# A change to a kernel

A Trainium2 kernel in raw Bass. Each change is traced through the code before it is run; then its result is given, and at the end why.

## The inputs

From the reference program:

~~~python
kernel_name = 'mk_gnn_resnorm_d4_gnn_r64_590b6a'
~~~

The reference program's inputs, by name, type and shape:

~~~text
x: float32 [50000, 256]
src: int32 [25000]
dst: int32 [25000]
edge_type_16: int32 [25000]
edge_type_24: int32 [25000]
edge_weight: float32 [25000]
L0_gnn_W: float32 [256, 512]
L0_gnn_gamma: float32 [256]
L0_gnn_beta: float32 [256]
L1_gnn_W1: float32 [16, 64, 4, 4]
L1_gnn_root1: float32 [256, 256]
L1_gnn_bias1: float32 [256]
L1_gnn_W2: float32 [16, 64, 4, 4]
L1_gnn_root2: float32 [256, 256]
L1_gnn_bias2: float32 [256]
L2_gnn_relation_emb: float32 [24, 256]
L2_gnn_fc_w: float32 [256, 512]
L2_gnn_fc_b: float32 [256]
L3_gnn_W1: float32 [256, 256]
L3_gnn_b1: float32 [256]
L3_gnn_W2: float32 [256, 256]
L3_gnn_b2: float32 [256]
~~~

## The kernel

This version passes the check below. Parts that the changes do not touch are left out, as marked.

~~~python
from contextlib import ExitStack
import math
import numpy as np
import concourse.bass as bass
from concourse import mybir
F32 = mybir.dt.float32
BF16 = mybir.dt.bfloat16
F16 = mybir.dt.float16
I32 = mybir.dt.int32
ALU = mybir.AluOpType
ACT = mybir.ActivationFunctionType
AX = mybir.AxisListType
P = 128
N_NODES, D, N_EDGES = 50000, 256, 25000
# ... lines 15 to 17 left out
HOP, OCT = 16, 8
ALL_ROWS = ROWS + HOP * P
# ... lines 20 to 23 left out
MAX_ITEMS = MAIN + 2 * (N_EDGES // (P + 1))
ITEM_CHUNKS = -(-(MAX_ITEMS + 3 * RING) // P)
ITEMS = ITEM_CHUNKS * P
R1, R2 = 16, 24
ROW = D + 2 * R2
# ... lines 29 to 40 left out
HOPS_FIXED = -(-TILES // HOP) - 1
OCTETS_FIXED = HOPS_FIXED * 2
LATER = -(-MAX_ITEMS // RING) * RING + 3 * RING - OCTETS_FIXED * OCT
LANDINGS = 3
# ... lines 45 to 50 left out
LOAD, STORE, LAST = range(3)
# ... lines 52 to 66 left out
        self.kind = sb("rel_kind", [1, CHUNKS], I32)
# ... lines 68 to 70 left out
        self.places = sb("places", [EP, 2, EC], I32)
class Phase:
# ... lines 73 to 83 left out
    def sb(self, name, shape, dt):
        return self.ctx.enter_context(self.nc.sbuf_tensor(f"{self.name}_{name}", shape, dt))
    def ps(self, name, shape, dt=F32):
        return self.ctx.enter_context(self.nc.psum_tensor(f"{self.name}_ps_{name}", shape, dt))
    def __exit__(self, *error):
        if error[0] is None:
# ... lines 90 to 92 left out
            for first, end in zip(firsts, ends):
                self.nc.gpsimd.sem_clear(range(first, end))
# ... lines 95 to 97 left out
    def __init__(self, sb, name, size=CHUNK_SLOTS * D):
        self.rows = sb(f"landing_{name}", [P, size], F32)
    def slots(self, count, width=D):
# ... lines 101 to 105 left out
def move_tiles(sp, graph, s, tiles, source, result, target, later=(), lead=0):
    streams = [(tiles, source, s["in_x"], s[s["x_done"]], lead)] + list(later)
# ... lines 108 to 117 left out
    rows = rows_of("store", LOAD, 0)
# ... lines 119 to 124 left out
    for stream in streams:
        for ahead in range(0, stream[4], RING):
            rows = rows_of("store", LOAD, ahead + RING)
            for k in range(min(RING, stream[4] - ahead)):
                load(stream, rows[k], k, ahead + k + 1)
    with sp.Fori(0, groups) as g:
        rows = rows_of("store", STORE, g * RING)
        next_rows = {n: rows_of(n, LOAD, (g + 1) * RING + n) for n in leads}
        for k in range(RING):
# ... lines 134 to 139 left out
            sp.dma_start(target[bass.ds(rows[k], P), :], result[:, k, :]).then_inc(s["stored"][k], 16)
# ... lines 141 to 149 left out
def gather_rows(pool, graph, s, index, gathered, source, extra=0, field=OTHER, count=N_NODES, between=None, wide=False, clear=False):
# ... lines 151 to 161 left out
        both = slice(slot, slot + 2)
# ... lines 163 to 190 left out
def ring_sems(ph, x_done, g_done="g_done", residual=False):
    s = {k: ph.sem(k) for k in ("zeroed", "out_ready", "passed", "index_copied")}
    s["in_x"] = [ph.sem(f"in_x{k}") for k in range(RING)]
    s["in_g"] = [ph.pool_dma_sem(f"in_g{k}") for k in range(PAIRS)]
    s["stored"] = [ph.sem(f"stored{k}") for k in range(RING)]
    if residual:
        s["in_res"] = [ph.sem(f"in_res{k}") for k in range(RING)]
# ... lines 198 to 200 left out
class Chain:
    def __init__(self, eng, sem):
        self.eng, self.sem, self.count = eng, sem, 0
    def step(self, instruction):
        self.count += 1
        instruction.then_inc(self.sem, 1)
        self.eng.wait_ge(self.sem, self.count)
# ... lines 208 to 237 left out
        self.before = sb("before", [P, P], BF16)
        self.not_before = sb("not_before", [P, P], BF16)
def make_constants(nc, c):
    with Phase(nc, "const") as ph:
        made, numbered, spared = ph.sem("made"), ph.sem("numbered"), ph.sem("spared")
        with nc.Block() as block:
# ... lines 244 to 250 left out
            def _(pool):
# ... lines 252 to 266 left out
                chain.step(pool.affine_select(out=c.before[:], in_=c.before[:], compare_op=ALU.is_ge, fill=1.0,
                                              base=0, pattern=[[-1, P]], channel_multiplier=1))
                chain.step(pool.affine_select(out=c.not_before[:], in_=c.not_before[:], compare_op=ALU.is_ge,
                                              fill=0.0, base=0, pattern=[[-1, P]], channel_multiplier=1))
class Tables:
# ... lines 272 to 276 left out
        self.base, self.end, self.tmp, self.tmp2, self.main, self.tile = (
            ph.sb(k, [P, ITEM_CHUNKS], F32) for k in ("base", "end", "tmp", "tmp2", "main", "tile"))
        self.junk = junk
        self.gi = ph.sb("gi", [P, 2], I32)
    def make(self, dve, c, graphs, chain):
# ... lines 282 to 286 left out
        for o in range(2):
# ... lines 288 to 294 left out
            mixed = slice(whole, whole + 1)
# ... lines 296 to 342 left out
def sort_edges(nc, c, arrays, graphs, relations, edges, item_records, item_rows, w, parts, a):
    src, dst, kind16, kind24, weight = arrays
    BATCH, WIDTH, JUNKS = 7, TILES + 1, 4
# ... lines 346 to 348 left out
    with Phase(nc, "sort") as ph:
# ... lines 350 to 370 left out
        def part_of(t, first, *shape):
            size = math.prod(shape)
            assert first + size <= RELATIONS * EC
            return t[:, first:first + size].rearrange("p (a b) -> p a b", b=shape[-1])
# ... lines 375 to 398 left out
        s_tab, s_rows, s_table = ph.sem("tab"), ph.sem("rows"), ph.sem("table")
# ... lines 400 to 403 left out
        with nc.Block() as block:
            @block.sync
            def _(sp):
# ... lines 407 to 412 left out
                loads = load_weights(nc, sp, s_weights, w, parts, a)
# ... lines 414 to 416 left out
                sp.wait_ge(s_weights, loads * 16)
            @block.vector
            def _(dve):
# ... lines 420 to 472 left out
                def find_rank(column):
                    for o in range(2):
# ... lines 475 to 477 left out
                        width = WIDTH + column
# ... lines 479 to 505 left out
                    chain.step(dve.scalar_tensor_tensor(b["count"][:], b["seed"][:], 2.0, b["seed"][:], ALU.is_ge, ALU.mult))
                    chain.step(dve.tensor_tensor_scan(b["end"][:], c.ones_row[:], b["count"][:], float(MAIN), ALU.mult, ALU.add))
                    chain.step(dve.tensor_tensor(b["base"][:], b["end"][:], b["count"][:], ALU.subtract))
# ... lines 509 to 587 left out
            def _(pool):
# ... lines 589 to 594 left out
                by_dst = Scatter(pool, s_dst, item_records[1][:], edges.places[:, 1, :], lambda column: rec[1][:, column, :])
# ... lines 596 to 616 left out
    def __init__(self, group, n, general=None):
        self.number = group * PAIRS + n
# ... lines 619 to 621 left out
        self.both = slice(self.slot, self.slot + 2)
        self.bank = self.slot // 2 % 2
        self.general = general if general is not None else isinstance(self.number, int) and self.number >= PAIRS_FIXED
# ... lines 625 to 643 left out
        for step, ahead in steps:
# ... lines 645 to 655 left out
        for step, ahead in steps:
# ... lines 657 to 663 left out
        for step, ahead in steps:
# ... lines 665 to 672 left out
        for step, ahead in steps:
# ... lines 674 to 680 left out
    def __init__(self, ph, name, eps, slots=RING):
# ... lines 682 to 717 left out
def mean_layer(nc, c, graph, w, gamma, beta, eps, x_in, x_both, x_out, edges, records, landing, unused):
    PAIRS_UNROLLED = TILES // RING * PAIRS
    with Phase(nc, "l0") as ph:
# ... lines 721 to 724 left out
        both = ph.sb("both", [P, HOP, 2 * D], F32)
# ... lines 726 to 728 left out
        ps_a = [ph.ps(f"a{k}", [P, 2 * D])[:, 0:D] for k in range(2)]
# ... lines 730 to 733 left out
        in_both = s["in_x"] + [ph.sem(f"in_x{k}") for k in range(RING, HOP)]
        s_records = [ph.pool_dma_sem(f"records{k}") for k in range(2)]
        inner, outer = Norm(ph, "inner", eps), Norm(ph, "outer", eps)
        with nc.Block() as block:
            @block.sync
            def _(sp):
# ... lines 740 to 745 left out
                for half in range(2):
                    rows = rows_of(load_regs, LOAD, half * RING)
# ... lines 748 to 752 left out
                with sp.Fori(0, hops) as g:
                    for half in range(2):
                        first = g * HOP + half * RING
                        rows = rows_of(store_regs, STORE, first)
                        next_rows = rows_of(load_regs, LOAD, first + HOP)
                        for k in range(RING):
                            sp.wait_ge(s["summed"], first + (k + 1))
                            load(next_rows[k], half * RING + k)
                            sp.wait_ge(s["out_ready"], first + (k + 1))
                            sp.dma_start(x_out[bass.ds(rows[k], P), :], result[:, k, :]).then_inc(s["stored"][k], 16)
# ... lines 763 to 769 left out
            def _(pool):
                by_dst = Scatter(pool, s_records, records[:], edges.places[:, 1, :], lambda column: edges.records[:, column, :])
# ... lines 772 to 778 left out
            def _(dve):
# ... lines 780 to 813 left out
                dve.memset(landing.slots(CHUNK_SLOTS)[:, RING:, :], 0.0).then_inc(s["rest_cleared"], 1)
# ... lines 815 to 852 left out
def count_edges_and_message(nc, c, graphs, all_node_rows, relations, records, name, blocks, x_in, messages, landing):
# ... lines 854 to 861 left out
    graph, node_rows = graphs[1], all_node_rows[1]
    assert FAST % P == 0 and FIRST_LOOK + 2 * FAST_GROUPS <= PAIRS_ALL
    with Phase(nc, name) as ph:
        R = CHUNK_RING
# ... lines 866 to 872 left out
        kind = ph.sb("kind", [P, RING, R1], BF16)
# ... lines 874 to 877 left out
        hot_t = ph.sb("hot_t", [P, 2, RING, P], F32)
        kind2 = ph.sb("kind2", [P, 2, RING, R1], F32)
        own = ph.sb("own", [P, 2, RING, R1], F32)
# ... lines 881 to 892 left out
        with nc.Block() as block:
            @block.sync
            def _(sp):
                rows = messages.rearrange("(c p) d -> p c d", p=P)
                def store(pair):
                    n = pair % (R // 2)
                    sp.wait_ge(s["message"], pair + 3)
                    sp.dma_start(rows[:, 2 * pair:2 * pair + 2, :], message[:, 2 * n:2 * n + 2, :]).then_inc(s_stored[n], 16)
# ... lines 901 to 920 left out
                with sp.Fori(FAST_GROUPS // 2, (groups + 1) // 2) as both:
                    for h in range(2):
                        first = sp.snap((both + 1) * 2 * RING + h * RING, min_val=0, max_val=ITEMS - RING)
                        sp.wait_ge(s["hot_t"], both * 2 + (h + 1))
# ... lines 925 to 950 left out
            def _(dve):
# ... lines 952 to 954 left out
                def make(item, half):
# ... lines 956 to 958 left out
                    kinds(kind[:, quad, :], item, HALF).then_inc(s["made"], 1)
# ... lines 960 to 965 left out
                def compare(g, odd):
                    if not odd:
                        dve.wait_ge(key_in[g % 2], (g // 2 + 1) * 16)
                    for k in range(odd * HALF, (odd + 1) * HALF):
# ... lines 970 to 972 left out
                        dve.tensor_scalar(same[:, j % 2, :], key_row[:, g % 2, k, :], key[:, j:j + 1], 0.0, ALU.is_equal, ALU.add,
                                          accum_out=graph.share[:, j:j + 1]).then_inc(s["compared"], 1)
                def look(j, h, lap):
                    dve.wait_ge(row_in[h], (lap - (FAST_GROUPS // 2 - 1)) * 16)
                    dve.sem_inc(s["passed"], 1)
                    dve.tensor_scalar(hot_t[:, h], row[:, h], c.item_id[:, 0:1], None, ALU.is_equal).then_inc(s["hot_t"], 1)
                    kinds(kind2[:, h], j, RING).then_inc(s["kind2"], 1)
                def take(j, g, h):
                    dve.wait_ge(s["looked"], g + 1)
                    dve.tensor_tensor(own[:, h], kind2[:, h], ps_e[h].rearrange("p (k r) -> p k r", r=R1), ALU.mult)\
                        .then_inc(s["own"], 1)
                    pass_wait(dve, s, s["own"], g + 1)
                    dve.tensor_reduce(graph.share[:, bass.ds(j, RING)], own[:, h], AX.X, ALU.add).then_inc(s["shared"], 1)
# ... lines 986 to 993 left out
                dve.memset(graph.share[:], 1.0).then_inc(s["chain"], 1)
# ... lines 995 to 1026 left out
                dve.tensor_scalar(graph.share[:], graph.share[:], 1.0, None, ALU.max).then_inc(s["chain"], 1)
# ... lines 1028 to 1049 left out
            def _(pe):
# ... lines 1051 to 1072 left out
                def count(g):
# ... lines 1074 to 1081 left out
                def look_up(g, h):
                    pe.load(last_regs, graph.table[0:1, LAST, bass.ds(g * RING, RING)])
                    pass_wait(pe, s, s["hot_t"], g + 1)
# ... lines 1085 to 1090 left out
                for q in range(2 * ITEM_CHUNKS):
# ... lines 1092 to 1096 left out
                    else:
                        first = q % ITEM_CHUNKS * P
# ... lines 1099 to 1102 left out
                pe.sem_inc(s["counted"], 2 * FAST_GROUPS)
# ... lines 1104 to 1121 left out
def message_phase(nc, c, relations, name, blocks, x_in, messages, landing):
    with Phase(nc, name) as ph:
        R = CHUNK_RING
# ... lines 1125 to 1136 left out
        with nc.Block() as block:
            @block.sync
            def _(sp):
                sp.dma_start(wide[:], blocks).then_inc(s_wide, 16)
                rows = messages.rearrange("(c p) d -> p c d", p=P)
# ... lines 1142 to 1220 left out
def relation_layer(nc, c, graph, name, root, bias, eps, x_in, messages, x_out, landing, residual=None, project=None):
    with Phase(nc, name) as ph:
# ... lines 1223 to 1237 left out
        s = ring_sems(ph, "turned", "b_done", residual is not None)
# ... lines 1239 to 1243 left out
        with nc.Block() as block:
            @block.sync
            def _(sp):
                later = () if residual is None else ((res, residual, s["in_res"], s["res_done"], 4 + 2 * r),)
# ... lines 1248 to 1252 left out
            def _(dve):
# ... lines 1254 to 1266 left out
                def add_bias(pair):
# ... lines 1268 to 1275 left out
                    else:
                        for j, k in pair.each():
                            pass_wait(dve, s, s["in_res"][k], (pair.lap + 1) * 16)
# ... lines 1279 to 1308 left out
            def _(act):
                def evacuate(pair):
# ... lines 1311 to 1314 left out
                    for j, k in pair.each():
                        act.activation(x_t[:, k, :], ps_x[pair.bank][:, k % 2, :], ACT.Copy,
                                       scale=graph.first[:, bass.ds(j, 1)]).then_inc(s["xt"], 1)
# ... lines 1318 to 1336 left out
            def _(pe):
                def turn(pair):
                    if not isinstance(pair.number, int) or pair.number > 1:
                        pe.wait_ge(s["xt"], pair.item - 2)
                    for j, k in pair.each():
                        pe.wait_ge(s["in_x"][k], (pair.lap + 1) * 16)
# ... lines 1343 to 1377 left out
def interaction_layer(nc, c, graph, w1, w2, bias, eps, x_in, x_out, landing):
    with Phase(nc, "l3") as ph:
# ... lines 1380 to 1389 left out
        ps_a, ps_x, ps_b = ([ph.ps(f"{n}{k}", [P, 2, D]) for k in range(2)] for n in "axb")
        both_bias = bias[:].unsqueeze(1).broadcast_to([P, 2, D])
        s = ring_sems(ph, "turned", "a_done", residual=True)
# ... lines 1393 to 1396 left out
        with nc.Block() as block:
            @block.sync
            def _(sp):
                move_tiles(sp, graph, s, x, x_in, result, x_out, ((res, x_in, s["in_res"], s["summed"], 2),), lead=8)
# ... lines 1401 to 1404 left out
            def _(dve):
# ... lines 1406 to 1440 left out
                def add(pair):
                    pair.wait(dve, s["inverted"])
                    for j, k in pair.each():
                        pass_wait(dve, s, s["in_res"][k], (pair.lap + 1) * 16)
# ... lines 1445 to 1470 left out
            def _(pe):
                def later(pair, n):
# ... lines 1473 to 1483 left out
                def turn(pair):
                    if later(pair, 2):
                        pe.wait_ge(s["xt"], pair.number - 1)
                    for j, k in pair.each():
                        pe.wait_ge(s["in_x"][k], (pair.lap + 1) * 16)
# ... lines 1489 to 1508 left out
class InverseRoot:
    def __init__(self, ph, name):
        self.v, self.log, self.y, self.a, self.b, self.root = (
            ph.sb(f"{name}_{k}", [P, HOP], F32) for k in ("v", "log", "y", "a", "b", "root"))
        self.have_v, self.logged, self.first, self.s_a, self.s_b, self.done = (
            ph.sem(f"{name}_{k}") for k in ("have_v", "logged", "first", "s_a", "s_b", "done"))
    def guess(self, act, shift, pair):
# ... lines 1516 to 1518 left out
        act.activation(self.y[:, pair.both], self.log[:, pair.both], ACT.Exp, scale=-0.5, bias=shift[:])\
            .then_inc(self.first, 1)
    def square(self, dve, pair):
        pair.wait(dve, self.first)
# ... lines 1523 to 1532 left out
class Octet:
    def __init__(self, group, n, general=None):
        self.number = group * 2 + n
        self.item = group * HOP + OCT * n
        self.base = OCT * (n % 2)
        self.half = n % 2
        self.lap = group + n // 2
        self.both = slice(self.base, self.base + OCT)
        self.dynamic = not isinstance(self.number, int)
        self.landing = self.half
        self.landings = self.lap + (1 - HOPS_FIXED + OCTETS_FIXED // LANDINGS)
        self.general = general if self.dynamic else self.number >= OCTETS_FIXED
        assert self.general is not None
        if not self.general and not self.dynamic:
            self.landing, self.landings = self.number % LANDINGS, self.number // LANDINGS + 1
        self.landed_at = slice(self.landing * OCT, (self.landing + 1) * OCT)
    def landed(self, loads):
        if self.general:
            return loads[1][self.half], (self.lap + (1 - HOPS_FIXED)) * (16 * OCT)
        return loads[0][self.half], (self.lap + 1) * 16
    def each(self):
        return [(self.item + q, self.base + q) for q in range(OCT)]
    def after(self, n):
        return self.dynamic or self.number >= n
    def wait(self, eng, sem):
        eng.wait_ge(sem, self.number + 1)
    def wait_items(self, eng, sem):
        eng.wait_ge(sem, self.item + OCT)
def load_hops(eng, graph):
    return (load_groups(eng, graph) + 1) // 2
def run_octets(eng, graph, steps):
    hops = load_hops(eng, graph)
    for n in range(-max(ahead for _, ahead in steps), 0):
        for step, ahead in steps:
            if n + ahead >= 0:
                step(Octet(0, n + ahead))
    for n in range(OCTETS_FIXED):
        for step, ahead in steps:
            step(Octet(0, n + ahead))
    with eng.Fori(HOPS_FIXED, hops) as g:
        for n in range(2):
            for step, ahead in steps:
# ... lines 1575 to 1602 stand in the diff
        ps_a = ps_s[:, 0:OCT * R2].rearrange("p (k r) -> p k r", r=R2)
        half_row = ROW // 2
        if last_hop:
            ps_g, ps_spare = ph.ps("g", [P, OCT, D]), ph.ps("spare", [P, 2 * D])[:, 0:TILES + 1]
# ... lines 1607 to 1612 stand in the diff
            if last_hop:
                return ps_g[:, q, :]
            if q == 7:
                return ps_s[:, OCT * R2:OCT * R2 + ROW]
            if q in (2, 5):
                return ps_g[:, q - q // 3 - 2:q - q // 3, ROW:ROW + half_row]
            return ps_g[:, q - q // 3, 0:ROW]
        def split(q):
            return not last_hop and q in (2, 5)
        def like_sums(q, rows):
            return rows.rearrange("p (a b) -> p a b", a=2) if split(q) else rows
        def parts_of(q):
            if not split(q):
                return [(sums(q), slice(0, width))]
            return [(sums(q)[:, a, :], slice(a * half_row, (a + 1) * half_row)) for a in range(2)]
        s = {k: ph.sem(k) for k in (
            "zeroed", "g_zeroed", "passed", "index_copied", "out_ready", "hot", "kind", "masked", "looked", "both", "own", "plain",
            "score", "e_done", "peak", "top", "wrapped", "old_top", "minus", "below", "empty", "shrunk", "chance", "p_turned", "made",
            "agg_done", "mixed", "added", "guarded", "squared", "summed",
            "scaled")}
        s["stored"] = [ph.sem(f"stored{k}") for k in range(HOP)]
        in_row = [ph.sem(f"in_row{k}") for k in range(2)]
        in_x, in_head, in_res = ([[ph.sem(f"{n}_{kind}{k}") for k in range(2)] for kind in ("fixed", "later")]
                                 for n in ("in_x", "in_head", "in_res"))
        in_g = [ph.pool_dma_sem(f"in_g{k}") for k in range(2 * LANDINGS)]
        inv = InverseRoot(ph, "inv")
        if last_hop:
            norm, inv2 = Norm(ph, "norm", None, HOP), InverseRoot(ph, "inv2")
        with nc.Block() as block:
            @block.sync
            def _(sp):
# ... lines 1644 to 1647 left out
                def load_names(octet):
                    if octet.after(2):
# ... lines 1650 to 1652 left out
                        sp.sem_inc(s["passed"], 1)
                    sp.dma_start(row[:, octet.both, :], node_rows[bass.ds(octet.item, OCT), :].partition_broadcast(P))\
                        .then_inc(in_row[octet.half], 16)
                def load_tiles(octet, target, source, columns, loads):
                    if octet.general:
                        rows = rows_of("load", LOAD, octet)
                        for q in range(OCT):
                            sp.dma_start(target[:, q, :], source[bass.ds(rows[q], P), columns]).then_inc(loads[1][octet.half], 16)
                    else:
# ... lines 1662 to 1672 stand in the diff
                    load_tiles(octet, head[:, octet.both, :], x_in, slice(D + R2, ROW), in_head)
                def load_res(octet):
                    if octet.after(1):
                        sp.wait_ge(s["summed"], octet.item)
                        sp.sem_inc(s["passed"], 1)
                    load_tiles(octet, res[:], residual, slice(0, D), in_res)
                def store(octet):
                    rows = rows_of("store", STORE, octet)
                    for q in range(OCT):
                        k = octet.base + q
                        if last_hop and q < SCALED_BY_DVE:
                            sp.wait_ge(s["scaled"], octet.number * SCALED_BY_DVE + (q + 1))
                        elif last_hop:
# ... lines 1686 to 1688 left out
                        sp.dma_start(x_out[bass.ds(rows[q], P), :], result[:, k, :]).then_inc(s["stored"][k], 16)
                hops = load_hops(sp, graph)
                for k in range(HOP):
                    sp.sem_inc(s["stored"][k], 16)
                for n in range(2):
                    load_names(Octet(0, n))
                    load_heads(Octet(0, n))
                    load_x(Octet(0, n))
                if last_hop:
                    load_res(Octet(0, 0))
                for n in (2, 3):
                    load_names(Octet(0, n))
                    load_heads(Octet(0, n))
                load_x(Octet(0, 2))
                load_names(Octet(0, 4))
                load_heads(Octet(0, 4))
                def serve(next_octet):
                    if last_hop:
                        load_res(next_octet(1))
                    load_x(next_octet(3))
# ... lines 1709 to 1718 stand in the diff
                    for n in range(2):
                        serve(lambda ahead: Octet(g, n + ahead, general=True))
                for k in range(HOP):
                    sp.wait_ge(s["stored"][k], (hops + 1) * 16)
# ... lines 1723 to 1729 stand in the diff
                    sp.wait_ge(in_row[h], (hops + (3 - h)) * 16)
                    sp.sem_inc(s["passed"], 1)
            @block.gpsimd
            def _(pool):
                limit = pool.alloc_register(f"limit_{name}")
                pool.reg_mov(limit, N_NODES - 1)
                if not last_hop:
                    for n in range(LANDINGS):
                        pool.memset(gathered[:, n * OCT:(n + 1) * OCT, :], 0.0).then_inc(s["g_zeroed"], 1)
                    pool.wait_ge(s["g_zeroed"], LANDINGS)
                def gather_by(octet, q, rows):
                    k = octet.landing * OCT + q
                    pool.indirect_dma_start(gathered[:, k, :], None, x_in[0:N_NODES, :], bass.IndirectOffsetOnAxis(ap=rows, axis=0),
                                            bounds_check=limit, oob_is_err=False).then_inc(in_g[k // 4], 16)
                def wait_free(octet, h):
                    places = 2 if octet.general else LANDINGS
                    if octet.after(places):
                        pool.wait_ge(s["agg_done"], octet.item + (h * 4 + 4 - places * OCT))
                        pool.sem_inc(s["passed"], 1)
                def gather(octet):
                    for h in range(2):
                        quad = slice(h * 4, h * 4 + 4)
# ... lines 1752 to 1771 left out
                with pool.Fori(fixed, hops) as g:
                    for h in range(2):
                        last = Octet(g + (2 - h), h, general=True)
                        for quad in range(2):
                            pool.wait_ge(in_g[last.landing * 2 + quad], last.landings * 64)
                            pool.sem_inc(s["passed"], 1)
                pool.wait_ge(in_g[2 * LANDINGS - 2], OCTETS_FIXED // LANDINGS * 64)
                pool.wait_ge(in_g[2 * LANDINGS - 1], OCTETS_FIXED // LANDINGS * 64)
            @block.vector
            def _(dve):
# ... lines 1782 to 1793 left out
                def find_kinds(o):
                    dve.tensor_tensor(kind[:, o.both, :],
                                      graph.meta[:, bass.ds(o.item, OCT), KIND].unsqueeze(2).broadcast_to([P, OCT, R2]),
                                      c.iota[:, 0:R2].unsqueeze(1).broadcast_to([P, OCT, R2]), ALU.is_equal)\
                        .then_inc(s["kind"], 1)
                def scores(o):
                    for h in range(2):
                        pass_wait(dve, s, in_g[o.landing * 2 + h], o.landings * 64)
                    o.wait(dve, s["looked"])
                    dve.tensor_tensor(both[:], ps_a, gathered[:, o.landed_at, D:D + R2], ALU.add).then_inc(s["both"], 1)
                    pass_wait(dve, s, s["kind"], o.number + 1)
                    o.wait(dve, s["both"])
                    dve.tensor_tensor(own[:], both[:], kind[:, o.both, :], ALU.mult).then_inc(s["own"], 1)
                    o.wait(dve, s["own"])
                    dve.tensor_reduce(plain[:], own[:], AX.X, ALU.add).then_inc(s["plain"], 1)
# ... lines 1809 to 1811 left out
                def guard(o):
                    pass_wait(dve, s, s["chance"], o.item + OCT)
                    if o.general:
                        o.wait(dve, s["empty"])
                        dve.tensor_tensor(guarded[:, o.half, :], share[:, o.both], empty[:, o.half, :], ALU.add)\
                            .then_inc(s["guarded"], 1)
                    else:
                        dve.scalar_tensor_tensor(guarded[:, o.half, :], peak[:, o.both], FLOOR, share[:, o.both], ALU.is_le, ALU.add)\
                            .then_inc(s["guarded"], 1)
                def add_self(o, h):
                    first, end = halves[h]
                    if h == 0:
                        pass_wait(dve, s, s["guarded"], o.number + 1)
                        pass_wait(dve, s, *o.landed(in_x))
                    if not last_hop and o.after(2):
                        pass_wait(dve, s, s["out_ready"], o.item + (end + 1 - HOP))
# ... lines 1828 to 1834 stand in the diff
                        return
                    first, end = halves[h]
                    if h == 0:
                        pass_wait(dve, s, s["shrunk"], o.number + 1)
                    pass_wait(dve, s, s["mixed"], o.item + end)
                    for j, k in o.each()[first:end]:
                        q = k % OCT
                        dve.wait_ge(s["added"], j + 1)
                        dve.scalar_tensor_tensor(z[:, k, :], z[:, (k - 1) % HOP, :], shrink[:, o.half, q:q + 1], z[:, k, :],
                                                 ALU.mult, ALU.add).then_inc(s["added"], 1)
                def maximum(o):
                    o.wait(dve, s["e_done"])
                    dve.tensor_reduce(peak[:, o.both], ps_e[:], AX.X, ALU.max).then_inc(s["peak"], 1)
                    if not o.general:
# ... lines 1849 to 1852 left out
                    if o.after(1):
                        pass_wait(dve, s, s["wrapped"] if o.half == 0 else s["top"], o.lap if o.half == 0 else o.number)
                    o.wait(dve, s["peak"])
                    dve.tensor_tensor_scan(top[:, o.base + 1:o.base + 1 + OCT], restart[:, bass.ds(o.item - OCTETS_FIXED * OCT, OCT)], peak[:, o.both],
                                           top[:, o.base:o.base + 1], ALU.add, ALU.max).then_inc(s["top"], 1)
                    o.wait(dve, s["top"])
                    dve.tensor_tensor(old_top[:], top[:, o.both], restart[:, bass.ds(o.item - OCTETS_FIXED * OCT, OCT)], ALU.add)\
                        .then_inc(s["old_top"], 1)
                    dve.tensor_scalar(below[:, o.half, :], top[:, o.base + 1:o.base + 1 + OCT], -1.0, -FLOOR, ALU.mult, ALU.min)\
                        .then_inc(s["below"], 1)
                    dve.tensor_scalar(empty[:, o.half, :], top[:, o.base + 1:o.base + 1 + OCT], FLOOR, None, ALU.is_le)\
# ... lines 1864 to 1867 left out
                    if o.half == 1:
                        dve.tensor_copy(top[:, 0:1], top[:, HOP:HOP + 1]).then_inc(s["wrapped"], 1)
# ... lines 1870 to 1872 left out
                def add_residual(o):
                    pass_wait(dve, s, inv.done, o.number + 1)
                    pass_wait(dve, s, *o.landed(in_res))
# ... lines 1876 to 1898 left out
                dve.tensor_scalar(restart[:], graph.keep[:, OCTETS_FIXED * OCT:OCTETS_FIXED * OCT + LATER], -2 * MASK, 2 * MASK, ALU.mult, ALU.add).then_inc(s["zeroed"], 1)
                dve.wait_ge(s["zeroed"], 2)
                dve.sem_inc(s["added"], OCTETS_FIXED * OCT + 1)
                for n in ("top", "old_top", "empty", "minus"):
                    dve.sem_inc(s[n], OCTETS_FIXED)
# ... lines 1904 to 1918 left out
            def _(act):
                def measure(o, first, n):
                    for j, k in o.each()[first:first + n]:
                        if o.general:
                            act.wait_ge(s["added"], j + 2)
                        else:
                            act.wait_ge(s["mixed"], j + 1)
# ... lines 1926 to 1959 left out
                act.sem_inc(s["shrunk"], OCTETS_FIXED)
# ... lines 1961 to 1971 left out
            def _(pe):
                def wait_sums(o, q):
                    if o.after(1):
                        pe.wait_ge(s["mixed"], o.item + (bank_end(q) - OCT))
                def aggregate(o, n):
                    if n % 2 == 0:
                        pe.wait_ge(s["made"], o.number * 2 + (n // 2 + 1))
                        pe.wait_ge(in_g[o.landing * 2 + n // 2], o.landings * 64)
                        pe.sem_inc(s["passed"], 1)
                    for j, k in o.each()[2 * n:2 * n + 2]:
                        q = k % OCT
                        wait_sums(o, q)
                        for out, cols in parts_of(q):
                            last = pe.matmul(out, hot[:, q, :], gathered[:, o.landing * OCT + q, cols], start=True, stop=True)
                        last.then_inc(s["agg_done"], 1)
                def spread(o, h):
# ... lines 1988 to 1990 left out
                    first = o.base + h * 4
                    if o.after(1):
                        pe.wait_ge(s["made"], o.number * 2 + (h - 1))
                    pe.matmul(ps_e[:, h * 4:h * 4 + 4, :], c.ident_b[:], mask[:, first:first + 4, :], start=True, stop=False)
                    for q in range(4):
                        last = pe.matmul(ps_e[:, h * 4 + q, :], score[:, first + q:first + q + 1].broadcast_to([P, P]),
                                         c.ident[:], start=False, stop=(q == 3))
                    if h == 1:
                        last.then_inc(s["e_done"], 1)
                def turn_chances(o, h):
                    pe.wait_ge(s["chance"], o.item + h * 4 + 4)
                    for q in range(4):
                        last = pe.transpose(ps_e[:, h * 4 + q, :], chance[:, h * 4 + q, :], c.ident[:])
# ... lines 2004 to 2017 stand in the diff
                if last_hop:
                    steps = [(part(aggregate, 0), 1), (part(aggregate, 1), 1), (part(aggregate, 2), 1), (part(spread, 0), 2),
                             (part(aggregate, 3), 1), (part(spread, 1), 2), (look_up, 3), (part(fill, 14), 2),
                             (part(turn_chances, 0), 2), (part(turn_chances, 1), 2)]
                else:
                    steps = [(part(aggregate, 0), 1), (part(aggregate, 1), 1), (part(spread, 0), 2), (part(spread, 1), 2),
                             (part(aggregate, 2), 1), (part(aggregate, 3), 1), (part(turn_chances, 0), 2), (look_up, 3),
                             (part(turn_chances, 1), 2)]
                run_octets(pe, graph, steps)
class Weights:
    def __init__(self, sb):
        self.heads = sb("heads_w", [P, 2, 2 * R2], F32)
        self.heads_bias = sb("heads_bias", [P, OCT, R2], F32)
# ... lines 2031 to 2039 left out
class WeightParts:
    def __init__(self, sb):
        self.fc = sb("fc", [P, 2, 2 * D + 1], F32)
        self.rel = sb("rel", [P, 2, R2], F32)
        self.bias2 = sb("bias2", [P, D], F32)
def load_weights(nc, sp, s_weights, w, parts, a):
    halves = "(b p) o -> p b o"
    loads = ((w.l0[:], a["L0_gnn_W"].rearrange(halves, p=P)),
# ... lines 2048 to 2064 left out
def combine_weights(nc, c, w, parts, graph, records):
    with Phase(nc, "weights") as ph:
# ... lines 2067 to 2070 left out
        with nc.Block() as block:
# ... lines 2072 to 2085 left out
            def _(pe):
                for f in range(2):
                    for side in range(2):
                        out = ps_h[:, (f * 2 + side) * R2:(f * 2 + side + 1) * R2]
                        first = (1 - side) * D + f * P
# ... lines 2091 to 2095 left out
def build(nc, a, out):
    def dram(name, shape, dt=F32):
        return nc.dram_tensor(name, shape, dt).ap()
    with ExitStack() as ctx:
        def sb(name, shape, dt):
            return ctx.enter_context(nc.sbuf_tensor(name, shape, dt))
        c, w = Constants(sb), Weights(sb)
        graphs = [Graph(sb, "by_src", False), Graph(sb, "by_dst", True)]
        by_src, by_dst = graphs
# ... lines 2105 to 2107 left out
        node_rows = [dram(f"node_rows{o}", (ITEMS, P), F16) for o in range(2)]
        x1, h, x3 = (dram(n, (ALL_ROWS, D)) for n in ("x1", "h", "x3"))
        x2, z = (dram(n, (ALL_ROWS, ROW)) for n in ("x2", "z"))
        with ExitStack() as first:
            def sb_first(name, shape, dt):
                return first.enter_context(nc.sbuf_tensor(name, shape, dt))
# ... lines 2114 to 2117 left out
            with ExitStack() as prep:
                def sb_prep(name, shape, dt):
                    return prep.enter_context(nc.sbuf_tensor(name, shape, dt))
# ... lines 2121 to 2123 left out
                sort_edges(nc, c, [a[n] for n in ("src", "dst", "edge_type_16", "edge_type_24", "edge_weight")],
                           graphs, relations, edges, item_records, item_rows, w, parts, a)
                combine_weights(nc, c, w, parts, by_src, item_records[0])
            landing = Landing(sb_first, "first")
            mean_layer(nc, c, by_src, w.l0, w.gamma, w.beta, w.eps, a["x"], a["x_both"], x1, edges, item_records[1], landing,
                       by_dst.meta)
            count_edges_and_message(nc, c, graphs, node_rows, relations, item_records[1], "ma", a["L1_gnn_W1"], x1,
                                    messages, landing)
            relation_layer(nc, c, by_dst, "l1a", w.root[0], w.bias[0], w.eps, x1, messages, h, landing)
            message_phase(nc, c, relations, "mb", a["L1_gnn_W2"], h, messages, landing)
# ... lines 2134 to 2141 stand in the diff
    x = np.zeros((ALL_ROWS, D), np.float32)
    x[:N_NODES] = a["x"]
    a["x"] = x
    for k, other in (("src", NO_NODE), ("dst", NO_NODE), ("edge_type_16", R1), ("edge_type_24", R2), ("edge_weight", 0)):
        a[k] = np.concatenate([a[k], np.full(EP * EC - N_EDGES, other, a[k].dtype)])
    a["x_both"] = np.concatenate([x, x.reshape(-1, P, 2, P).transpose(0, 3, 2, 1).reshape(ALL_ROWS, D)], axis=1)
    for k in ("L0_gnn_W", "L2_gnn_relation_emb", "L3_gnn_W1", "L3_gnn_W2"):
        a[k] = a[k].T
    for k in ("L1_gnn_W1", "L1_gnn_W2"):
# ... lines 2151 to 2155 left out
def kernel(**inputs):
# ... lines 2157 to 2160 left out
    aps = {k[3:]: nc.dram_tensor(k, v.shape, mybir.dt.from_np(v.dtype), kind="ExternalInput").ap()
           for k, v in arrays.items()}
    out = nc.dram_tensor("out", (ALL_ROWS, D), F32, kind="ExternalOutput").ap()
# ... lines 2164 to 2166 left out
~~~

## The check

Each version is built for the chip and then run in the instruction-level simulator with its race detector on. The run must end, and the outputs must be finite and agree with the reference within bounds. A version can fail by a data race, a semaphore race, a deadlock, NaN or inf, wrong values, a read of memory that it has not written, or a refusal by the build. The simulator fills memory that was never written with NaN and refuses most reads of bytes that still belong to an earlier tile.

## Change 1, to the kernel above

~~~diff
--- before.py
+++ after.py
@@ -1575,28 +1575,29 @@
                 step(Octet(g, n + ahead, general=True))
 def part(step, n):
     return lambda o: step(o, n)
-def attention_hop(nc, c, graph, name, node_rows, w, x_in, x_out, landing, residual=None):
+def attention_hop(nc, c, graph, name, node_rows, w, x_in, x_out, landing, unused, residual=None):
     last_hop = residual is not None
     width = D if last_hop else ROW
     with Phase(nc, name) as ph:
-        x = ph.sb("x", [P, HOP, width], F32)
-        head = ph.sb("head", [P, HOP, R2], F32)
+        x = ph.sb("x", [P, HOP if last_hop else LANDINGS * OCT, width], F32)
+        head = ph.sb("head", [P, HOP, R2], F32) if last_hop else None
         gathered = landing.slots(LANDINGS * OCT, ROW)
         index = ph.sb("index", [P, 2, OCT], I32)
         row = ph.sb("row", [P, HOP, P], F16)
         hot_t = ph.sb("hot_t", [P, HOP, P], F32)
         mask = ph.sb("mask", [P, HOP, P], BF16)
-        kind = ph.sb("kind", [P, HOP, R2], F32)
+        def part_of(rows, first, count):
+            return rows[:, first * R2:(first + count) * R2].rearrange("p (k r) -> p k r", r=R2)
+        kind, both, own = (part_of(unused[0], first, count) for first, count in ((0, HOP), (HOP, OCT), (HOP + OCT, OCT)))
+        restart = unused[1][:, 0:LATER]
         chance, hot = ph.sb("chance", [P, OCT, P], F32), ph.sb("hot", [P, OCT, P], F32)
         z = ph.sb("z", [P, HOP, width], F32)
         result = ph.sb("result", [P, HOP, width], F32)
-        both, own = ph.sb("both", [P, OCT, R2], F32), ph.sb("own", [P, OCT, R2], F32)
         plain, score, old_top = ph.sb("plain", [P, OCT], F32), ph.sb("score", [P, HOP], F32), ph.sb("old_top", [P, OCT], F32)
         peak, top = ph.sb("peak", [P, HOP], F32), ph.sb("top", [P, HOP + 1], F32)
         minus, shrink, below, empty, guarded = (ph.sb(k, [P, 2, OCT], F32) for k in ("minus", "shrink", "below", "empty", "guarded"))
         share, total_sq = (ph.sb(k, [P, HOP], F32) for k in ("share", "total_sq"))
         squares = ph.sb("squares", [P, OCT, D], BF16)
-        restart = ph.sb("restart", [P, LATER], F32)
         res = ph.sb("res", [P, OCT, D], F32) if last_hop else None
         ps_e = ph.ps("e", [P, OCT, P])
         ps_s = ph.ps("s", [P, 2 * D])
@@ -1607,6 +1608,10 @@
         else:
             ps_g = ph.ps("g", [P, 5, 2 * D])
         halves = ((0, 4), (4, OCT)) if last_hop else ((0, 3), (3, OCT))
+        def x_places(o):
+            return o.both if last_hop else o.landed_at
+        def own_projection(o, q):
+            return head[:, o.base + q, :] if last_hop else x[:, o.landing * OCT + q, D + R2:ROW]
         def bank_end(q):
             return (q | 1) + 1 if last_hop else 3 if q < 3 else 6 if q < 6 else q + 1
         def sums(q):
@@ -1662,11 +1667,14 @@
                         tiles = source[bass.ds(octet.item * P, OCT * P), :].rearrange("(k p) d -> p k d", p=P)
                         sp.dma_start(target, tiles[:, :, columns]).then_inc(loads[0][octet.half], 16)
                 def load_x(octet):
-                    if octet.after(2):
-                        sp.wait_ge(s["mixed"], (octet.number - 1) * OCT)
+                    places = 2 if last_hop or octet.general else LANDINGS
+                    if octet.after(places):
+                        sp.wait_ge(s["mixed"], (octet.number - (places - 1)) * OCT)
                         sp.sem_inc(s["passed"], 1)
-                    load_tiles(octet, x[:, octet.both, :], x_in, slice(0, width), in_x)
+                    load_tiles(octet, x[:, x_places(octet), :], x_in, slice(0, width), in_x)
                 def load_heads(octet):
+                    if not last_hop:
+                        return
                     if octet.after(2):
                         sp.wait_ge(s["looked"], octet.number - 1)
                         sp.sem_inc(s["passed"], 1)
@@ -1709,10 +1717,11 @@
                     load_names(next_octet(5))
                     load_heads(next_octet(5))
                     store(next_octet(0))
-                LOOPED = (OCTETS_FIXED - 5) // 2
-                with sp.Fori(0, LOOPED) as g:
-                    for n in range(2):
-                        serve(lambda ahead: Octet(g, n + ahead, general=False))
+                LOOPED = (OCTETS_FIXED - 5) // 2 if last_hop else 0
+                if last_hop:
+                    with sp.Fori(0, LOOPED) as g:
+                        for n in range(2):
+                            serve(lambda ahead: Octet(g, n + ahead, general=False))
                 for n in range(2 * LOOPED, OCTETS_FIXED):
                     serve(lambda ahead: Octet(0, n + ahead))
                 with sp.Fori(HOPS_FIXED, hops) as g:
@@ -1723,7 +1732,7 @@
                     sp.sem_inc(s["passed"], 1)
                 with sp.Fori(HOPS_FIXED, hops) as g:
                     for h in range(2):
-                        for loads, later in ((in_x, 2), (in_head, 4)) + (((in_res, 0),) if last_hop else ()):
+                        for loads, later in ((in_x, 2),) + (((in_head, 4), (in_res, 0)) if last_hop else ()):
                             sp.wait_ge(*Octet(g + (later + 2 - 2 * h) // 2, h, general=True).landed(loads))
                             sp.sem_inc(s["passed"], 1)
                 for h in range(2):
@@ -1828,7 +1837,7 @@
                     for j, k in o.each()[first:end]:
                         q = k % OCT
                         dve.wait_ge(s["agg_done"], o.item + bank_end(q))
-                        dve.scalar_tensor_tensor(like_sums(q, z[:, k, :]), like_sums(q, x[:, k, :]),
+                        dve.scalar_tensor_tensor(like_sums(q, z[:, k, :]), like_sums(q, x[:, x_places(o).start + q, :]),
                                                  guarded[:, o.half, q:q + 1], sums(q), ALU.mult, ALU.add).then_inc(s["mixed"], 1)
                 def add_up(o, h):
                     if not o.general:
@@ -2004,14 +2013,15 @@
                     last.then_inc(s["p_turned"], 1)
                 def look_up(o):
                     o.wait(pe, s["hot"])
-                    pe.wait_ge(*o.landed(in_head))
+                    pe.wait_ge(*o.landed(in_head if last_hop else in_x))
                     if o.after(1):
                         pe.wait_ge(s["both"], o.number)
                     if not last_hop and o.after(2):
                         pe.wait_ge(s["mixed"], (o.number - 1) * OCT)
                     pe.matmul(ps_s[:, 0:OCT * R2], c.ident[:], w.heads_bias[:].rearrange("p k r -> p (k r)"), start=True, stop=False)
                     for j, k in o.each():
-                        last = pe.matmul(ps_a[:, k % OCT, :], hot_t[:, k, :], head[:, k, :], start=False, stop=(k % OCT == OCT - 1))
+                        last = pe.matmul(ps_a[:, k % OCT, :], hot_t[:, k, :], own_projection(o, k % OCT),
+                                         start=False, stop=(k % OCT == OCT - 1))
                     last.then_inc(s["looked"], 1)
                 def fill(o, n):
                     keep_busy(pe, c, ps_spare, n)
@@ -2134,8 +2144,8 @@
             relation_layer(nc, c, by_dst, "l1b", w.root[1], w.bias[1], w.eps, h, messages, x2, landing, residual=x1,
                            project=w.heads)
         landing = Landing(sb, "last", LANDINGS * OCT * ROW)
-        attention_hop(nc, c, by_src, "l2a", node_rows[0], w, x2, z, landing)
-        attention_hop(nc, c, by_src, "l2b", node_rows[0], w, z, x3, landing, residual=x2)
+        attention_hop(nc, c, by_src, "l2a", node_rows[0], w, x2, z, landing, (by_dst.share, by_dst.first))
+        attention_hop(nc, c, by_src, "l2b", node_rows[0], w, z, x3, landing, (by_dst.share, by_dst.first), residual=x2)
         interaction_layer(nc, c, by_dst, w.l3[0], w.l3[1], w.l3_bias, w.eps, x3, out, landing)
 def laid_out(inputs):
     a = {k: np.asarray(v) for k, v in inputs.items()}
~~~

### Trace

1. The diff, hunk by hunk.
 - Signature and buffers: `x` has 24 slots of ROW in the first hop (16 before). `head` exists only in the last hop. `kind`, `both` and `own` become views of `unused[0]`, and `restart` a view of `unused[1]`.
 - Helpers `x_places` (`o.both` or `o.landed_at`) and `own_projection` (`head`, or columns D+R2:ROW of `x`).
 - `load_x`: 3 places for fixed octets of the first hop. `load_heads`: returns at once there.
 - `serve` loop: fully unrolled in the first hop. Closing waits: `in_head` dropped there.
 - `add_self` reads `x` at the new place. `look_up` waits on `in_x` and reads `x` as the weights' partner operand.
 - Call sites pass `(by_dst.share, by_dst.first)`.

2. Constants. TILES is 391, so HOPS_FIXED = 25 − 1 = 24 and OCTETS_FIXED = 48. HOP 16 is two RINGs, so RING is 8. ROW = 256 + 48 = 304. With MAIN taken as about 391, MAX_ITEMS is 391 + 2·193 = 777, LATER = 784 + 24 − 384 = 424, ITEM_CHUNKS = 7 and ITEMS = 896.

3. Space. `x` grows by 8·304·4 = 9728 bytes. `head` 1536, `kind` 1536, `both` and `own` 1536 and `restart` 1696 go, 6304 in all. Net growth in the first hop is 3424 bytes per partition; the last hop shrinks. The total cannot be formed from the printed lines.

4. Do the borrowed views fit? `kind`, `both` and `own` end at column (16+8+8)·24 = 768. `share` is indexed by item, so it likely has ITEMS = 896 columns. `restart` takes 424 columns of `first`, which is indexed by item as well. The three ranges 0:384, 384:576 and 576:768 are disjoint. Both hops write `kind` in `find_kinds`, `both` and `own` in `scores`, and `restart` from `graph.keep` before its use in `maximum`. The hop's `graph` is `by_src`, so `share` and `first` of `by_dst` are not its own tables. Whether `interaction_layer`, which gets `by_dst`, reads them later stands in left-out lines.

5. Slot reuse of `x`. Fixed octet 3 waits `mixed` ≥ (3−2)·8 = 8, so octet 0, the previous user of slots 0–7, is mixed. Middle, octet 24: waits 176, so octets 0..21 are mixed, and landing 0 was used by 21. Transition: octet 48 is general, landing 0, waits 376 (octets 0..46); the last user is 45. Octet 49, landing 1, waits 384; last user 46. Octet 50, landing 0, waits 392, so 48 is mixed. The bytes are also read by `look_up` on PE, but `mixed` of an octet needs its `aggregate`, which PE issues after its `look_up`; `mixed` needs the chances derived from `looked` too. No overwrite here.

6. Does `look_up` now wait for a load that waits for it? Octet o is looked up in PE iteration o−3, after `aggregate` of o−2. A general `load_x(o)` waits for octets up to o−2 mixed. `look_up` itself already held `pe.wait_ge(s["mixed"], (o.number - 1) * OCT)`, the same count. Fixed loads wait for less. For octet 2, looked up at n = −1, `load_x(2)` has no wait. No cycle in the printed lines.

7. Operands. `x[:, slot, D + R2:ROW]` is 24 fp32 columns, the shape of `head[:, k, :]`, in SBUF, fit for a moving operand. The source slice `slice(0, width)` with width ROW brings those columns. `like_sums` on `x[:, start+q, :]` splits 304 into 2·152, as before. Legal.

8. The semaphores of `x`. There are three places now, yet `in_x` still has two semaphores per kind: `sp.dma_start(...).then_inc(loads[0][octet.half], 16)`. Octets n and n+2 share one. Can both be in flight? Steady case: `load_x(n+2)` for n ≥ 1 waits `mixed` ≥ n·8, so octet n−1 is mixed. That needs `aggregate(n-1)`, issued by PE in iteration n−2; `look_up(n)` stands in iteration n−3, before it, and holds the wait on `in_x` for octet n. So octet n's sixteen increments are all in before load n+2 issues. The DVE wait in `add_self(n)` may come later, but its count is already met by then, with the data landed.

9. First trip, n = 0. SP issues `load_x(0)` on `in_x` fixed 0, `load_x(1)` on fixed 1, then `load_names(2)`, `load_names(3)`, and `load_x(2)` on fixed 0. With `places` = 3, `octet.after(3)` is false for number 2, so `mixed` is not waited for. Before the change `load_x(2)` waited `mixed` ≥ 8.

10. Does something else on SP hold `load_x(2)` back? `load_heads(2)` and `load_heads(3)` held `looked` ≥ 1 and ≥ 2, and either would have proved that `look_up(0)` passed its wait. Both now return at once in this hop. What remains is the wait in `load_names`, whose lines are left out. It guards `row`, which is filled under `in_row` and feeds `hot_t`. `hot_t` has two octets of room, so its octets 0 and 1 need neither PE nor `in_x`. No printed line ties that chain to `in_x`.

11. Consequence. Octet 0's load and octet 2's load can both be adding to `in_x` fixed 0 while PE in `look_up(0)` waits for `(self.lap + 1) * 16` = 16, and DVE in `add_self(0)` waits for the same 16. The Trainium skill's DMA page says each of up to 16 engines posts its own +1 independently, that completion is not FIFO per issuing engine, and that two DMAs in flight on one semaphore can fill the count early. Twelve increments of load 0 with four of load 2 meet the wait, with part of slots 0–7 unlanded. Being issued earlier on the same queue does not order load 0's completion.

12. The rest. In the closing waits, `(in_x, 2)` still matches `load_x(next_octet(3))`, since the lead of 3 is unchanged. No load uses `in_head` in the first hop, so dropping its waits leaves nothing behind. Unrolling `serve` gives octets 0..47 with `Octet(0, n + ahead)`, where `general` comes from number ≥ 48; `load_x(48)` at n = 45 is general, as the later semaphores expect. These close.

13. Weighing. Slot reuse, shapes and deadlock close. The fault met first is the startup of hop l2a: `load_x(2)` shares a semaphore with `load_x(0)` and no printed line puts `look_up(0)`'s wait between them. The stale read of `x` that could follow is its consequence; the ambiguous wait comes first. The left-out wait in `load_names` and later uses of `by_dst.share` and `by_dst.first` are the remaining uncertainty. The forecast is a semaphore race.

Verdict before the run: it fails with a semaphore race (chance of passing: 17 in 100).

### Result

The version passed the check. It also gave the right result on a Trainium2 chip.

## Why change 1 passed

A near version failed with a data race:

~~~text
RaceCondition: Single-core race (core 0)
READ(l2a_x) without proper synchronization with prior op WRITE(l2a_x) that updates l2a_in_x_fixed1 to 32, but this READ only waited on l2a_in_x_fixed1 >= 16 since its last clear or decrement (816 increments before that are not counted). The prior op is SDMA packets on HWDGE queue of SP (qSPDynamicHW) engines 0,1,2,3,4,5,6,7,8,9,10,11,12,13,14,15 (#3137 on engine 0).
[cut]
~~~

From that version to this one:

~~~diff
--- before.py
+++ after.py
@@ -1718,8 +1718,9 @@
                     load_heads(next_octet(5))
                     store(next_octet(0))
-                LOOPED = (OCTETS_FIXED - 5) // 2
-                with sp.Fori(0, LOOPED) as g:
-                    for n in range(2):
-                        serve(lambda ahead: Octet(g, n + ahead, general=False))
+                LOOPED = (OCTETS_FIXED - 5) // 2 if last_hop else 0
+                if last_hop:
+                    with sp.Fori(0, LOOPED) as g:
+                        for n in range(2):
+                            serve(lambda ahead: Octet(g, n + ahead, general=False))
                 for n in range(2 * LOOPED, OCTETS_FIXED):
                     serve(lambda ahead: Octet(0, n + ahead))
~~~

The easiest place to break is agreement on a tile's slot. `x_places` gives `o.landed_at` in the first hop. `Octet` sets `self.landing` to `self.number % LANDINGS` only `if not self.general and not self.dynamic`; a loop-variable octet keeps `self.landing = self.half`. PE runs the fixed octets unrolled through `run_octets`, so it reads number modulo 3. DVE's call is left out, but it very likely does the same. SP must therefore also use plain integers, which `LOOPED = ... if last_hop else 0` with `if last_hop:` ensures.

In the near version SP loads octet 3 inside `sp.Fori`. It lands in place 1, slots 8 to 15, after waiting only for `mixed` ≥ 8, meaning octet 0. Octet 1's tiles are in those slots, and its readers wait for 16 on `in_x_fixed1`. Octet 3's load raises that semaphore to 32. This matches the message's numbers; octets 1 and 3 are likely the pair, as the message does not name them. Unrolled, octet 3 goes to place 0, just freed by octet 0. The last hop may keep its loop because `x_places` uses `o.both` there. The deciding rule comes from the code: loader and readers must compute one slot. The message confirms it.

The trace in hindsight. Steps 11 and 13 went wrong. Step 9 reads the printed lines rightly: `load_x(2)` itself no longer waits. Step 10 found, rightly, "No printed line ties that chain to `in_x`", and step 11 turned that into a fault although `load_names(2)` and `load_names(3)` stand between the two loads with their waits unprinted. The correct close was "undecided". The sharing of `in_x` fixed 0 by `load_x(0)` and `load_x(2)` is in the passing version. The DMA page makes it a hazard if both are in flight, and neither the simulator's pass nor one correct chip run shows what orders them.

Step 12 visited the decisive edit, but checked only `general` and the semaphores in "Unrolling `serve` gives octets 0..47". Step 5 assumed modulo-3 slots without asking why SP gets them. The printed condition `not self.dynamic` in `Octet` would have shown that the unrolling is what makes those slots true. The arithmetic of steps 5, 6 and 8 holds on recount.

To carry over. When a buffer goes from two to three rotating places, work out the slot separately in each engine's loop form, because here an octet with a loop variable falls back to its half while an unrolled fixed one uses number modulo 3. A missing printed wait beside left-out waits leaves a semaphore question open.
